# A change to a kernel

A Trainium2 kernel in raw Bass. Each change is traced through the code before it is run; then its result is given, and at the end why.

## The inputs

From the reference program:

~~~python
kernel_name = 'mk_decoder_postln_d1_seqx_r8_18f8ac'
~~~

The reference program's inputs, by name, type and shape:

~~~text
x: float32 [4, 256, 256]
ctx_1024: float32 [4, 256, 128]
L0_attn_wq: float32 [256, 256]
L0_attn_wk: float32 [256, 256]
L0_attn_wv: float32 [256, 256]
L0_attn_wo: float32 [256, 256]
L0_attn_rel_pos: float32 [127, 8]
L0_xattn_in_proj_w: float32 [256, 128]
L0_xattn_conv_w: float32 [256, 1, 4]
L0_xattn_conv_b: float32 [256]
L0_xattn_x_proj_w: float32 [40, 256]
L0_xattn_dt_proj_w: float32 [256, 8]
L0_xattn_dt_proj_b: float32 [256]
L0_xattn_A_log: float32 [256, 16]
L0_xattn_D: float32 [256]
L0_ffn_Wr: float32 [256, 4]
L0_ffn_br: float32 [4]
L0_ffn_Wg: float32 [4, 256, 1024]
L0_ffn_Wu: float32 [4, 256, 1024]
L0_ffn_Wd: float32 [4, 1024, 256]
~~~

## The kernel

This version passes the check below. Parts that the changes do not touch are left out, as marked.

~~~python
from contextlib import ExitStack
import concourse.bass as bass
from concourse import mybir
F32 = mybir.dt.float32
BF16 = mybir.dt.bfloat16
F16 = mybir.dt.float16
I32 = mybir.dt.int32
U32 = mybir.dt.uint32
ALU = mybir.AluOpType
ACT = mybir.ActivationFunctionType
AX = mybir.AxisListType
P = 128
BATCH, SEQ, DM = 4, 256, 256
TOK = BATCH * SEQ
TT = TOK // P
KT = DM // P
HEADS, DH = 32, 8
HALF = 512
DC = 128
STATES, TAPS, RANK = 16, 4, 8
# ... lines 21 to 24 left out
QUADS = HEADS // 4
VW = DH + 1
SPREAD = 2 * SEQ - 1
EXPERTS, DFF = 4, 1024
FT = DFF // P
SLOTS = TT + EXPERTS - 1
EPS = 1e-5
# ... lines 32 to 38 stand in the diff
    with ExitStack() as stack:
        def sb(name, shape, dt=F32):
            return stack.enter_context(nc.sbuf_tensor(name, shape, dt))
        def sem(name):
            return stack.enter_context(nc.semaphore(name))
        def dram(name, shape, dt):
            return nc.dram_tensor(name, shape, dt, kind="Internal").ap()
# ... lines 46 to 52 stand in the diff
        woT = sb("woT", [P, KT, DM])
        vaug = sb("vaug", [P, TT, HEADS, VW])
# ... lines 55 to 57 left out
        yT = sb("yT", [P, KT, TOK])
        wr_s = sb("wr_s", [P, KT, EXPERTS])
        br_s = sb("br_s", [P, EXPERTS])
        stats = sb("stats", [P, TT, 6])
        mv = sb("mv", [P, TT, 2])
        rstd = sb("rstd", [P, TT])
        nwt = sb("nwt", [P, TT])
        veps = sb("veps", [P, TT])
        ARENA = 41 * 1024
        arena = sb("arena", [P, ARENA])
        top = [0]
        def carve(cols, *shape, dt=F32, rows=P):
            a = arena[0:rows, top[0]:top[0] + cols]
            top[0] += cols
            assert top[0] <= ARENA, top[0]
            if dt != F32:
                a = a.bitcast(dt)
            if len(shape) == 2:
                a = a.rearrange("p (a b) -> p a b", a=shape[0])
            if len(shape) == 3:
                a = a.rearrange("p (a b c) -> p a b c", a=shape[0], b=shape[1])
            return a
        stacks = [carve(HEADS // 2 * SEQ // 2, HEADS // 2, SEQ, dt=BF16) for _ in range(4)]
        qst, kst = stacks[0::2], stacks[1::2]
        stacks_top = top[0]
        prob = [carve(4 * SEQ) for _ in range(4)]
        ctxS = [carve(QUADS * SEQ, QUADS, SEQ) for _ in range(2)]
        ctxn = carve(DM)
        ctxnT = carve(KT * P, KT, P)
        negm = [carve(2 * HEADS, 2, HEADS) for _ in range(2)]
# ... lines 88 to 93 stand in the diff
        wg_s = carve(EXPERTS * KT * DFF)
# ... lines 95 to 101 stand in the diff
        dtu = carve(KT * TOK, KT, TOK)
        bc3 = carve(TOK, 2, TOK, dt=BF16, rows=96)
        sel = carve(STATES * P // 2, STATES, P, dt=BF16, rows=96)
# ... lines 105 to 113 stand in the diff
        ctxT = carve(TOK)
        top[0] = stacks_top
# ... lines 116 to 129 left out
        assert top[0] <= weights_at - 256
        top[0] = weights_at
# ... lines 132 to 138 stand in the diff
        top[0] = weights_at
        spt = carve(KT * TOK, KT, TOK)
        top[0] = dtu_at
        wT = carve(3 * KT * DM, 3 * KT, DM)
        inw = carve(KT * DC, KT, DC)
        inwT = carve(DM)
        assert top[0] <= dtu_at + KT * TOK
# ... lines 146 to 158 stand in the diff
        gate_w = carve(TT)
        oh = carve(TT * EXPERTS, TT, EXPERTS)
# ... lines 161 to 165 left out
        thr = carve(TT)
# ... lines 167 to 170 left out
        ones32 = carve(32)
        pos = carve(TT)
        slot_no = carve(SLOTS)
        e_cmp = carve(SLOTS)
        e_of = carve(SLOTS)
        e_int = carve(SLOTS, dt=I32)
# ... lines 177 to 197 stand in the diff
        ld_w = sem("ld_w")
        ld_misc = sem("ld_misc")
        consts = sem("consts")
# ... lines 201 to 204 left out
        u_ready = sem("u_ready")
        split_ready = sem("split_ready")
# ... lines 207 to 212 stand in the diff
        da_ready = sem("da_ready")
        scanned = sem("scanned")
        prod_ready = sem("prod_ready")
        y_added = sem("y_added")
        pe_mark = sem("pe_mark")
        act_mark = sem("act_mark")
        dve_mark = sem("dve_mark")
# ... lines 220 to 226 stand in the diff
        diag_out = sem("diag_out")
        hank_in = sem("hank_in")
# ... lines 229 to 236 left out
        b_scores = sem("b_scores")
        p_ready = sem("p_ready")
        pv_done = sem("pv_done")
        pv_out = sem("pv_out")
        tail_pe = sem("tail_pe")
        tail_dve = sem("tail_dve")
# ... lines 243 to 265 stand in the diff
        ge_ready = sem("ge_ready")
        h_ready = sem("h_ready")
# ... lines 268 to 295 left out
        def _(sp):
# ... lines 297 to 335 left out
            def send_max(b):
                sp.wait_ge(m_ready, b + 1)
                for hh in range(2):
                    sp.dma_start(qst[b % 2][64 * hh + ROWS:64 * hh + ROWS + 1, :, :],
                                 negmT[16 * hh:16 * hh + 16, :]).then_inc(m_in, 16)
            for b in range(2):
                sp.wait_ge(ones_rows, b + 1)
# ... lines 343 to 345 left out
            sp.wait_ge(scan_in, 1)
            sp.wait_ge(split_ready, BATCH)
            def load_gate_up(dst, src, e):
# ... lines 349 to 372 stand in the diff
            g = nc.gpsimd
            order = [0]
            def link(ins):
                order[0] += 1
                ins.then_inc(pool_order, 1)
                pool.wait_ge(pool_order, order[0])
            link(g.memset(identf[:, :], 0.0))
            g.affine_select(out=identf[:, :], in_=identf[:, :], compare_op=ALU.not_equal, fill=1.0, base=0,
                            pattern=[[-1, P]], channel_multiplier=1).then_inc(consts, 1)
            g.memset(xpB, 0.0)
            g.memset(xpC, 0.0)
            g.memset(xin[:, :, :, 0:PAD], 0.0).then_inc(consts, 1)
            link(g.memset(flip[:, :], 0.0))
            g.affine_select(out=flip[:, :], in_=flip[:, :], compare_op=ALU.not_equal, fill=1.0, base=-(P - 1),
                            pattern=[[1, P]], channel_multiplier=1)
            link(g.memset(sel, 0.0))
            for k in range(3):
                link(g.affine_select(out=sel, in_=sel, compare_op=ALU.not_equal, fill=1.0, base=-32 * k,
                                     pattern=[[-1, STATES], [0, P]], channel_multiplier=1))
            g.memset(vaug[:, :, :, DH:VW], 1.0)
            link(g.memset(rows_s[:, :, :], 0.0))
            for buf in range(2):
                if buf:
                    pool.wait_ge(pe_fill, F_Q)
                for lo in (32, 96):
                    ins = g.memset(kst[buf][lo:lo + 32, :, :], 1.0)
                    link(ins)
# ... lines 400 to 405 stand in the diff
                    wait_evac(pool, F_C + b // 2)
                link(g.tensor_copy(bc3[:, :, cols], bcf[:, :, cols]))
                link(g.tensor_tensor(bcf[:, :, cols], bcf[:, :, cols], bc3[:, :, cols], ALU.subtract))
                link(g.tensor_copy(bc3[32:64, :, cols], bcf[32:64, :, cols]))
                link(g.tensor_copy(bc3[64:96, :, cols], bcf[64:96, :, cols]))
                link(g.tensor_tensor(bc3[64:96, :, cols], bcf[64:96, :, cols], bc3[64:96, :, cols], ALU.subtract))
# ... lines 412 to 447 stand in the diff
            def begin(j):
                if j >= 8:
                    wait_evac(pe, j - 8)
                return j % 8
            pe.wait_ge(consts, 1)
# ... lines 453 to 523 left out
            project_u(F_C, xpC, 96)
            wait_evac(pe, FILLS - 1)
# ... lines 526 to 532 stand in the diff
                    last = mm(ps[:, 4 + m % 2, i * SEQ:(i + 1) * SEQ], sel[:, n, :],
                              bc3[:, i, b * SEQ:(b + 1) * SEQ], start=True, stop=True)
                last.then_inc(bc_ready, 1)
            pe.wait_ge(hank_ready, 1)
            def scores_a(b, pair, qt, n):
                bank = n % 2
                hh, h0 = pair // 8, 2 * pair % 16
# ... lines 540 to 548 left out
            def scores_b(b, qd, kt, pr):
# ... lines 550 to 552 left out
                hh, h0 = qd // 4, 4 * qd % 16
# ... lines 554 to 577 left out
            def misc_begin():
                if misc[0]:
                    pe.wait_ge(tail_dve, misc[0])
                misc[0] += 1
            def turn_max(b):
                pe.wait_ge(a_max, 32 * (b + 1))
                misc_begin()
                for qt in range(KT):
                    last = nc.tensor.transpose(ps[0:HEADS, 7, qt * P:(qt + 1) * P], negm[b % 2][:, qt, :],
                                               identf[:, :])
                last.then_inc(tail_pe, 1)
            def tail(b, step):
                qt, k = step // 4, step % 4
                if k < 2:
                    pe.wait_ge(pv_out, QUADS * (b + 1) + 1)
                misc_begin()
                if k < 2:
                    for i in range(4):
                        last = nc.tensor.transpose(ps[:, 7, i * P:(i + 1) * P],
                                                   ctxS[b % 2][:, 4 * k + i, qt * P:(qt + 1) * P], identf[:, :])
                elif k == 2:
                    for i in range(KT):
                        last = nc.tensor.transpose(ps[:, 7, i * P:(i + 1) * P], ctxn[:, i * P:(i + 1) * P],
                                                   identf[:, :])
                else:
                    for i in range(KT):
# ... lines 604 to 609 stand in the diff
                    scores_a(*unit)
            turn_max(0)
            spread(0)
            for b in range(BATCH):
                pe.wait_ge(m_in, 32 * (b + 1))
                for qd in range(QUADS):
                    if qd in (0, 4) and b + 1 < BATCH:
                        pe.wait_ge(stack_in[(b + 1) % 2][qd // 4], 16 * 12 * ((b + 1) // 2 + 1))
                    for i in range(4):
# ... lines 619 to 622 left out
                            scores_a(*unit)
# ... lines 624 to 658 stand in the diff
            mm(ps[:, 5, 0:EXPERTS * TT], ltri, oh_cols, start=True, stop=True)
            mm(ps[:, 6, 0:EXPERTS * TT], ones_b, oh_cols, start=True, stop=True).then_inc(count_pe, 1)
# ... lines 661 to 680 stand in the diff
                            last = mm(ps[:, b0 + fh, :], xcur[:, k, :],
                                      w[:, bass.ds((e * KT + k) * DFF + fh * HALF, HALF)], start=(k == 0), stop=(k == KT - 1))
                last.then_inc(gu_done, 1)
            def turn_h(s):
                pe.wait_ge(h_ready, s + 1)
                for f in range(FT):
                    last = nc.tensor.transpose(ps[:, 4 + f // 4, (f % 4) * P:(f % 4 + 1) * P],
                                               hcur[:, f * P:(f + 1) * P], identf[:, :])
                last.then_inc(ht_pe, 1)
            def down(s, e):
                pe.wait_ge(ht_ready, s + 1)
                pe.wait_ge(z_ready, s + 1)
                for f in range(FT):
                    last = mm(ps[:, 6, 0:DM], hT[:, f, :], wd_s[:, bass.ds((e * FT + f) * DM, DM)], start=(f == 0),
                              stop=(f == FT - 1))
# ... lines 696 to 707 stand in the diff
            A = nc.scalar.activation
# ... lines 709 to 711 left out
            for j in range(2):
                bank = filled(F_CTX + j)
                A(ctxT[:, j * HALF:(j + 1) * HALF], ps[:, bank, :], ACT.Copy).then_inc(act_evac, 1)
            bank = filled(F_DTW)
            A(dtwT, ps[0:RANK, bank, 0:DM], ACT.Copy).then_inc(act_evac, 1)
            act.wait_ge(consts, 2)
# ... lines 718 to 756 left out
            for j in range(4):
                bank = filled(F_V + j)
                A(vaug[:, 2 * j:2 * j + 2, :, 0:DH].rearrange("p t h d -> p (t h) d"),
                  ps[:, bank, :].rearrange("p (h d) -> p h d", d=DH), ACT.Copy).then_inc(act_evac, 1)
            for i, f in enumerate((F_B, F_C)):
                for hf in range(2):
                    bank = filled(f + hf)
                    A(bcf[:, i, hf * HALF:(hf + 1) * HALF], ps[0:96, bank, :], ACT.Copy).then_inc(act_evac, 1)
            def decay(m):
                b, n = m // STATES, m % STATES
                act.wait_ge(scanned, m + 1 if m >= 4 else 4)
                for k in range(KT):
                    A(dA[m % 4][:, k, 1:SEQ], dts[:, k, b * SEQ + 1:(b + 1) * SEQ], ACT.Exp,
                      scale=acol[:, k, n:n + 1]).then_inc(da_ready, 1)
# ... lines 771 to 776 stand in the diff
                if slot >= 2:
# ... lines 778 to 817 stand in the diff
            put_hT(SLOTS - 1)
        @block.vector
        def _(dve):
            v = nc.vector
            order = [0]
            def link(ins):
                order[0] += 1
                ins.then_inc(dve_order, 1)
                dve.wait_ge(dve_order, order[0])
            R = RANK + 2 * STATES
            dve.wait_ge(consts, 2)
# ... lines 829 to 888 left out
            dve.sem_inc(pv_out, 1)
            dve.sem_inc(scan_in, 1)
            def inject(m):
                b = m // STATES
                dve.wait_ge(bc_ready, m + 1)
                v.tensor_tensor(dBu[m % 2], dtu[:, :, b * SEQ:(b + 1) * SEQ],
                                ps[:, 4 + m % 2, 0:SEQ].rearrange("p (o l) -> p o l", o=1)
                                .broadcast_to([P, KT, SEQ]), ALU.mult).then_inc(dbu_ready, 1)
            def scan(m):
                flat = "p k l -> p (k l)"
                dve.wait_ge(dbu_ready, m + 1)
                dve.wait_ge(da_ready, 2 * m + 2)
# ... lines 901 to 922 stand in the diff
                dve.wait_ge(tail_pe, misc[0])
            def put_max(b):
                misc_filled()
                if b:
                    dve.wait_ge(m_in, 32 * b)
                link(v.tensor_scalar_mul(negmT, ps[0:HEADS, 7, 0:SEQ], -1.0))
                dve.sem_inc(m_ready, 1)
                dve.sem_inc(tail_dve, 1)
            def tail(b, step):
                qt, k = step // 4, step % 4
                misc_filled()
                if k < 2:
                    quad = ps[:, 7, :].rearrange("p (h c) -> p h c", c=32)
                    link(v.reciprocal(rcp.rearrange("p (h o) -> p h o", o=1), quad[:, :, DH:VW]))
                    v.tensor_tensor(ctxn[:, k * P:(k + 1) * P].rearrange("p (h d) -> p h d", d=DH),
                                    quad[:, :, 0:DH],
                                    rcp.rearrange("p (h o) -> p h o", o=1).broadcast_to([P, 16, DH]),
                                    ALU.mult).then_inc(tail_dve, 1)
                elif k == 2:
                    v.tensor_copy(ctxnT.rearrange("p k t -> p (k t)"), ps[:, 7, 0:DM]).then_inc(tail_dve, 1)
                else:
                    t = 2 * b + qt
                    v.tensor_tensor(xres[:, t, :], xres[:, t, :], ps[:, 7, 0:DM], ALU.add).then_inc(tail_dve, 1)
# ... lines 946 to 951 stand in the diff
            put_max(0)
            for b in range(BATCH):
                for qd in range(QUADS):
                    for i in range(4):
# ... lines 956 to 958 left out
                        for unit in quarter(a_units(b + 1, qd), i):
# ... lines 960 to 1021 stand in the diff
            link(v.tensor_tensor(lg, lg, lmax3, ALU.subtract))
# ... lines 1023 to 1026 left out
                link(v.tensor_tensor(run, run, oh[:, :, e], ALU.max))
            dve.sem_inc(oh_ready, 1)
# ... lines 1029 to 1036 stand in the diff
            link(v.tensor_copy(total.rearrange("p e t -> p (e t)"), ps[:, 6, 0:EXPERTS * TT]))
            for e in range(EXPERTS):
# ... lines 1039 to 1053 left out
            for t in range(TT):
                v.tensor_scalar(onehot[t], iota16, pos[:, t:t + 1], None, ALU.is_equal).then_inc(hot_ready, 1)
            link(v.tensor_scalar(e_of, slot_no, tile0[:, 1:2], None, ALU.is_ge))
            for e in range(2, EXPERTS):
                link(v.scalar_tensor_tensor(out=e_of, in0=slot_no, scalar=tile0[:, e:e + 1], in1=e_of,
# ... lines 1059 to 1072 stand in the diff
                    ins.then_inc(row_order, 1)
# ... lines 1074 to 1080 stand in the diff
                step(v.bn_aggr(mv[:, 0, :], stats[:, 0, :]))
                dve.sem_inc(z_ready, 1)
# ... lines 1083 to 1089 left out
                v.tensor_scalar(row, zrow, mv[:, 0, 0:1], rs, ALU.subtract, ALU.mult).then_inc(row_ready, 1)
            dve.sem_inc(row_ready, 1)
# ... lines 1092 to 1117 left out
~~~

## The check

Each version is built for the chip and then run in the instruction-level simulator with its race detector on. The run must end, and the outputs must be finite and agree with the reference within bounds. A version can fail by a data race, a semaphore race, a deadlock, NaN or inf, wrong values, a read of memory that it has not written, or a refusal by the build. The simulator fills memory that was never written with NaN and refuses most reads of bytes that still belong to an earlier tile. The race detector takes semaphore waits and drains, with what follows from them, as order. Queue order serves between TensorE's matmuls and transposes, except in the row-tile case below; on another engine it does not order a compute instruction's write after an earlier compute instruction's read, whatever the distance. It also counts as data races, when nothing orders them, two engines on one PSUM bank and 32-partition quadrant, reads included; two matmuls from different row tiles of one tiling mode into one bank and quadrant; and two Pool instructions in which different Q7 cores both read or both write the same 16 partitions, the cores being counted from each operand's start partition. A wait on an engine's compute instruction covers its earlier compute instructions. Most reads of SBUF or PSUM bytes last written under another tensor's name are refused, padding included.

## Change 1, to the kernel above

~~~diff
--- before.py
+++ after.py
@@ -32,7 +32,6 @@
 LOG1P = [1.0, -0.499998927, 0.333297104, -0.249516159, 0.196632743, -0.152696669, 0.105436236, -0.0563736148,
          0.0195425283, -0.00317605701]
 RSQRT_SEED = 0x5F3759DF
-XW = DM + 4
 FAR = 2048
 def decoder_layer(nc, x, ctx_in, wq, wk, wv, wo, rel_pos, in_proj_w, conv_w, conv_b, x_proj_w, dt_proj_w,
                   dt_proj_b, A_log, D, Wr, br, Wg, Wu, Wd, out):
@@ -46,7 +45,7 @@
         diag_d = dram("diag_d", (1, SPREAD), F32)
         qp_d = [dram(f"qp{i}_d", (DM, TOK), BF16) for i in range(3)]
         kp_d = [dram(f"kp{i}_d", (DM, TOK), BF16) for i in range(3)]
-        x2_d = dram("x2_d", (TOK, XW), F32)
+        x2_d = dram("x2_d", (TOK, DM), F32)
         xres = sb("xres", [P, TT, DM])
         identf = sb("identf", [P, P])
         flip = sb("flip", [P, P], F16)
@@ -88,6 +87,7 @@
         negmT = carve(SEQ // 2, dt=BF16, rows=HEADS)
         rcp = carve(16)
         acol = carve(KT * STATES, KT, STATES)
+        lg = carve(TT * EXPERTS, TT, EXPERTS)
         weights_at = stacks_top + 4096 + 4096 + 1024
         assert top[0] <= weights_at
         top[0] = weights_at
@@ -95,7 +95,7 @@
         wu_s = carve(EXPERTS * KT * DFF)
         wd_s = carve(EXPERTS * FT * DM)
         weights_end = top[0]
-        late_at = weights_at + EXPERTS * KT * DFF + 2 * KT * DFF
+        late_at = weights_at + (EXPERTS + 1) * KT * DFF
         top[0] = late_at
         dts = carve(KT * TOK, KT, TOK)
         dtu_at = top[0]
@@ -105,9 +105,14 @@
         tiles_at = top[0]
         dA = [carve(HALF, KT, SEQ) for _ in range(4)]
         dBu = [carve(HALF, KT, SEQ) for _ in range(2)]
-        hst = [carve(HALF, KT, SEQ) for _ in range(2)]
-        prod = [carve(HALF, KT, SEQ) for _ in range(4)]
-        assert top[0] <= weights_end
+        hst = [carve(HALF, KT, SEQ) for _ in range(4)]
+        crow = [carve(SEQ) for _ in range(2)]
+        gate_at = weights_end - 3 * KT * SEQ
+        assert top[0] <= gate_at and gate_at >= weights_end - FT * DM
+        top[0] = gate_at
+        sg = carve(KT * SEQ, KT, SEQ)
+        gated = carve(KT * SEQ, KT, SEQ)
+        x2T = carve(KT * SEQ, KT, SEQ)
         top[0] = stacks_top // 2
         w_raw = carve(4 * KT * DM, 4 * KT, DM)
         ctx_tok = carve(TT * DC, TT, DC)
@@ -132,7 +137,6 @@
         xin = carve(KT * BATCH * PB, KT, BATCH, PB)
         u = carve(KT * TOK, KT, TOK)
         ta = carve(KT * TOK, KT, TOK)
-        tb = carve(KT * TOK, KT, TOK)
         bcf = carve(2 * TOK, 2, TOK, rows=96)
         dtlow = carve(TOK, rows=RANK)
         assert top[0] <= late_at
@@ -146,13 +150,9 @@
         top[0] = tiles_at
         rest = [carve(KT * TOK, KT, TOK) for _ in range(2)]
         xT = carve(KT * TOK, KT, TOK)
+        tb = carve(KT * TOK, KT, TOK)
         assert top[0] <= weights_end
         top[0] = 0
-        sg = carve(TT * DM, TT, DM)
-        gated = carve(TT * DM, TT, DM)
-        x2T = carve(KT * TOK, KT, TOK)
-        x2 = carve(TT * XW, TT, XW)
-        lg = carve(TT * EXPERTS, TT, EXPERTS)
         ex = carve(TT * EXPERTS, TT, EXPERTS)
         lmax = carve(TT)
         lsum = carve(TT)
@@ -177,21 +177,20 @@
         idx = carve(SLOTS, dt=U32)
         ltri = carve(P // 2, dt=BF16)
         ones_b = carve(P // 2, dt=BF16)
-        tokid = carve(TT, dt=F16)[:, 0:TT]
+        tokg = carve(2 * TT * 2, TT, 4, dt=F16)
+        gslot = carve(SLOTS)
         iota16 = carve(SLOTS * P // 2, dt=F16)
-        assert top[0] <= weights_at, (top[0], weights_at)
-        top[0] = 0
+        assert top[0] <= stacks_top // 2
+        top[0] = stacks_top // 2
         onehot = [carve(SLOTS * P // 2, dt=F16) for _ in range(TT)]
-        assert top[0] <= 3 * TT * DM
-        rows_s = sb("rows_s", [P, SLOTS, XW])
-        top[0] = 0
-        xsT = carve(KT * SLOTS * P, KT, SLOTS * P)
+        xrow = carve(DM)
         xcur = carve(KT * P, KT, P)
         ge = carve(DFF)
         hcur = carve(DFF)
         hT = carve(FT * P, FT, P)
         zrow = carve(DM)
         assert top[0] <= weights_at
+        rows_s = sb("rows_s", [P, SLOTS, DM])
         ps = stack.enter_context(nc.psum_tensor("ps", [P, 8, HALF], F32))
         ld_ctx = sem("ld_ctx")
         ld_x = sem("ld_x")
@@ -207,6 +206,8 @@
         dbu_ready = sem("dbu_ready")
         row_order = sem("row_order")
         sp_exp = sem("sp_exp")
+        c_ready = sem("c_ready")
+        hc_ready = sem("hc_ready")
         a_exp = sem("a_exp")
         scan_in = sem("scan_in")
         bc_ready = sem("bc_ready")
@@ -220,7 +221,6 @@
         dve_order = sem("dve_order")
         act_order = sem("act_order")
         pool_order = sem("pool_order")
-        mixer_done = sem("mixer_done")
         part_ready = [[sem(f"part_ready{n}{i}") for i in range(3)] for n in range(2)]
         part_out = [sem(f"part_out{i}") for i in range(3)]
         diag_ready = sem("diag_ready")
@@ -243,23 +243,19 @@
         x1_ready = sem("x1_ready")
         sg_ready = sem("sg_ready")
         gated_ready = sem("gated_ready")
-        back_pe = sem("back_pe")
         x2_ready = sem("x2_ready")
-        x2t_pe = sem("x2t_pe")
-        x2t_out = sem("x2t_out")
-        logit_pe = sem("logit_pe")
         logit_dve = sem("logit_dve")
         gate_exp = sem("gate_exp")
         oh_ready = sem("oh_ready")
         count_pe = sem("count_pe")
         hot_ready = sem("hot_ready")
         idx_pe = sem("idx_pe")
-        x2_full = sem("x2_full")
         x2_out = sem("x2_out")
         idx_ready = sem("idx_ready")
         rows_in = [sem(f"rows_in{s}") for s in range(SLOTS)]
-        xs_pe = sem("xs_pe")
-        xs_out = sem("xs_out")
+        xrow_ready = sem("xrow_ready")
+        xt_pe = sem("xt_pe")
+        last_wd = sem("last_wd")
         w_in = sem("w_in")
         xcur_ready = sem("xcur_ready")
         gu_done = sem("gu_done")
@@ -349,24 +345,33 @@
                 for k in range(KT):
                     sp.dma_start(dst[:, (e * KT + k) * DFF:(e * KT + k + 1) * DFF],
                                  src[e, k * P:(k + 1) * P, :]).then_inc(w_in, 16)
-            early = [(wg_s, Wg, e) for e in range(EXPERTS)] + [(wu_s, Wu, e) for e in range(2)]
+            early = [(wg_s, Wg, e) for e in range(EXPERTS)] + [(wu_s, Wu, 0)]
+            def load_down(e):
+                sp.dma_start(wd_s[:, e * FT * DM:(e + 1) * FT * DM].rearrange("p (k f) -> p k f", k=FT),
+                             Wd[e].rearrange("(k p) f -> p k f", p=P)).then_inc(w_in, 16)
+            def store_x2(b):
+                sp.wait_ge(x2_ready, b + 1)
+                sp.dma_start(x2_d.rearrange("(t p) c -> p t c", p=P)[:, 2 * b:2 * b + 2, :],
+                             xres[:, 2 * b:2 * b + 2, :]).then_inc(x2_out, 16)
             for b in range(BATCH):
                 for hh in range(2):
+                    if hh == 1 and b + 1 < BATCH:
+                        send_max(b + 1)
                     if b + 2 < BATCH:
                         sp.wait_ge(b_scores, 4 * (QUADS * b + 4 * (hh + 1)))
                         load_stack(b + 2, hh)
                     if early:
                         load_gate_up(*early.pop(0))
-                if b + 1 < BATCH:
-                    send_max(b + 1)
+                if b:
+                    store_x2(b - 1)
             sp.wait_ge(y_added, STATES * BATCH)
-            for e in range(2, EXPERTS):
+            for e in range(1, EXPERTS):
                 load_gate_up(wu_s, Wu, e)
-            for e in range(EXPERTS):
-                sp.dma_start(wd_s[:, e * FT * DM:(e + 1) * FT * DM].rearrange("p (k f) -> p k f", k=FT),
-                             Wd[e].rearrange("(k p) f -> p k f", p=P)).then_inc(w_in, 16)
-            sp.wait_ge(x2_full, 1)
-            sp.dma_start(x2_d.rearrange("(t p) c -> p t c", p=P), x2).then_inc(x2_out, 16)
+            for e in range(EXPERTS - 1):
+                load_down(e)
+            store_x2(BATCH - 1)
+            sp.wait_ge(oh_ready, 1)
+            load_down(EXPERTS - 1)
             sp.wait_ge(out_done, 16 * SLOTS)
         @block.gpsimd
         def _(pool):
@@ -400,6 +405,21 @@
                 pool.sem_inc(ones_rows, 1)
                 if buf == 0:
                     pool.sem_inc(consts, 1)
+            def routing_constants():
+                pool.wait_ge(b_scores, 4 * 3 * QUADS)
+                link(g.iota(thr, pattern=[[P, TT]], base=0, channel_multiplier=0,
+                            allow_small_or_imprecise_dtypes=True))
+                link(g.iota(slot_no, pattern=[[1, SLOTS]], base=0, channel_multiplier=0,
+                            allow_small_or_imprecise_dtypes=True))
+                link(g.iota(iota16, pattern=[[1, SLOTS * P]], base=0, channel_multiplier=0,
+                            allow_small_or_imprecise_dtypes=True))
+                link(g.iota(tokg[:, :, 0], pattern=[[P, TT]], base=-FAR, channel_multiplier=1,
+                            allow_small_or_imprecise_dtypes=True))
+                link(g.memset(ones32, 1.0))
+                link(g.memset(ones_b, 1.0))
+                link(g.memset(ltri, 1.0))
+                g.affine_select(out=ltri, in_=ltri, compare_op=ALU.is_gt, fill=0.0, base=0,
+                                pattern=[[1, P]], channel_multiplier=-1).then_inc(consts, 1)
             for b in range(BATCH):
                 cols = slice(b * SEQ, (b + 1) * SEQ)
                 if b % 2 == 0:
@@ -412,36 +432,49 @@
                 pool.sem_inc(split_ready, 1)
             for m in range(STATES * BATCH):
                 b = m // STATES
-                pool.wait_ge(prod_ready, m + 1)
+                if m == 3 * STATES + 8:
+                    routing_constants()
+                h = hst[m % 4]
+                pool.wait_ge(scanned, m + 5)
+                pool.wait_ge(c_ready, m + 1)
+                g.tensor_tensor(h, h, crow[m % 2].rearrange("p (o l) -> p o l", o=1).broadcast_to([P, KT, SEQ]),
+                                ALU.mult).then_inc(hc_ready, 1)
+                pool.wait_ge(hc_ready, m + 1)
                 y = yT[:, :, b * SEQ:(b + 1) * SEQ]
                 if m:
                     pool.wait_ge(y_added, m)
-                g.tensor_tensor(y, y, prod[m % 4], ALU.add).then_inc(y_added, 1)
-            pool.wait_ge(x1_ready, 1)
-            g.iota(thr, pattern=[[P, TT]], base=0, channel_multiplier=0, allow_small_or_imprecise_dtypes=True)
-            g.iota(slot_no, pattern=[[1, SLOTS]], base=0, channel_multiplier=0,
-                   allow_small_or_imprecise_dtypes=True)
-            g.iota(iota16, pattern=[[1, SLOTS * P]], base=0, channel_multiplier=0,
-                   allow_small_or_imprecise_dtypes=True)
-            g.iota(tokid, pattern=[[P, TT]], base=-FAR, channel_multiplier=1,
-                   allow_small_or_imprecise_dtypes=True)
-            g.memset(ones32, 1.0)
-            g.memset(ones_b, 1.0)
-            link(g.memset(ltri, 1.0))
-            g.affine_select(out=ltri, in_=ltri, compare_op=ALU.is_gt, fill=0.0, base=0,
-                            pattern=[[1, P]], channel_multiplier=-1).then_inc(consts, 1)
-            pool.wait_ge(x2_out, 16)
-            pool.wait_ge(idx_ready, 1)
-            for s in range(SLOTS):
+                g.tensor_tensor(y, y, h, ALU.add).then_inc(y_added, 1)
+            def gather(s):
                 g.indirect_dma_start(out=rows_s[:, s, :], out_offset=None, in_=x2_d,
                                      in_offset=bass.IndirectOffsetOnAxis(ap=idx[:, s:s + 1], axis=0),
                                      bounds_check=TOK - 1, oob_is_err=False).then_inc(rows_in[s], 16)
-            for s in range(SLOTS):
+            def hand_row(s):
+                pool.wait_ge(rows_in[s], 16)
+                if s:
+                    pool.wait_ge(xt_pe, s)
+                g.tensor_copy(xrow, rows_s[:, s, :]).then_inc(xrow_ready, 1)
+            def scatter(s):
                 pool.wait_ge(row_ready, s + 2)
                 g.indirect_dma_start(out=out.rearrange("b s d -> (b s) d"),
                                      out_offset=bass.IndirectOffsetOnAxis(ap=idx[:, s:s + 1], axis=0),
-                                     in_=rows_s[:, s, 0:DM], in_offset=None,
+                                     in_=rows_s[:, s, :], in_offset=None,
                                      bounds_check=TOK - 1, oob_is_err=False).then_inc(out_done, 16)
+            pool.wait_ge(x2_out, 16 * BATCH)
+            pool.wait_ge(idx_ready, 1)
+            for s in range(3):
+                gather(s)
+            hand_row(0)
+            for s in range(3, 7):
+                gather(s)
+            hand_row(1)
+            for s in range(7, SLOTS):
+                gather(s)
+            for s in range(2, SLOTS):
+                hand_row(s)
+                if s >= 3:
+                    scatter(s - 3)
+            for s in range(SLOTS - 3, SLOTS):
+                scatter(s)
         @block.tensor
         def _(pe):
             mm = nc.tensor.matmul
@@ -526,7 +559,8 @@
             def spread(m):
                 b, n = m // STATES, m % STATES
                 if m >= 2:
-                    pe.wait_ge(prod_ready, m - 1)
+                    pe.wait_ge(dbu_ready, m - 1)
+                    pe.wait_ge(c_ready, m - 1)
                 if n == 0:
                     pe.wait_ge(split_ready, b + 1)
                 for i in range(2):
@@ -604,6 +638,29 @@
                         last = mm(ps[:, 7, 0:DM], ctxnT[:, i, :], woT[:, i, :], start=(i == 0),
                                   stop=(i == KT - 1))
                 last.then_inc(tail_pe, 1)
+            def turn_back(b):
+                pe.wait_ge(gated_ready, b + 1)
+                misc_begin()
+                for i in range(4):
+                    lt, k = i // 2, i % 2
+                    last = nc.tensor.transpose(ps[:, 7, i * P:(i + 1) * P], gated[:, k, lt * P:(lt + 1) * P],
+                                               identf[:, :])
+                last.then_inc(tail_pe, 1)
+            def turn_x2(b):
+                pe.wait_ge(x2_ready, b + 1)
+                misc_begin()
+                for i in range(4):
+                    k, lt = i // 2, i % 2
+                    last = nc.tensor.transpose(ps[:, 7, i * P:(i + 1) * P], xres[:, 2 * b + lt, k * P:(k + 1) * P],
+                                               identf[:, :])
+                last.then_inc(tail_pe, 1)
+            def route(b):
+                misc_begin()
+                for lt in range(2):
+                    for k in range(KT):
+                        last = mm(ps[:, 7, lt * EXPERTS:(lt + 1) * EXPERTS], x2T[:, k, lt * P:(lt + 1) * P],
+                                  wr_s[:, k, :], start=(k == 0), stop=(k == KT - 1))
+                last.then_inc(tail_pe, 1)
             for hh in range(2):
                 pe.wait_ge(stack_in[0][hh], 16 * 12)
                 for unit in [u_ for qd in range(QUADS) for u_ in a_units(0, qd) if u_[1] // 8 == hh]:
@@ -624,35 +681,22 @@
                         scores_b(b, qd, i // 2, i % 2)
                         if i == 1 and (b or qd):
                             weigh(b - (qd == 0), (qd - 1) % QUADS)
-                    if qd == 7 and b + 1 < BATCH:
-                        turn_max(b + 1)
-                    if b and qd >= 1:
-                        for step in ([qd - 1] if qd < 7 else [6, 7]):
-                            tail(b - 1, step)
+                        if b and 1 <= qd <= 4 and i % 2 == 1:
+                            tail(b - 1, 2 * (qd - 1) + i // 2)
+                        if b and (qd, i) == (5, 3):
+                            turn_back(b - 1)
+                        if b and (qd, i) == (6, 3):
+                            turn_x2(b - 1)
+                        if b + 1 < BATCH and (qd, i) == (7, 1):
+                            turn_max(b + 1)
+                        if b and (qd, i) == (7, 3):
+                            route(b - 1)
             weigh(BATCH - 1, QUADS - 1)
             for step in range(8):
                 tail(BATCH - 1, step)
-            pe.wait_ge(gated_ready, 1)
-            for j in range(4):
-                for i in range(4):
-                    t, k = 2 * j + i // 2, i % 2
-                    b, lt = t // 2, t % 2
-                    last = nc.tensor.transpose(ps[:, j, i * P:(i + 1) * P],
-                                               gated[:, k * BATCH + b, lt * P:(lt + 1) * P], identf[:, :])
-                last.then_inc(back_pe, 1)
-            pe.wait_ge(x2_ready, 1)
-            for j in range(4):
-                for i in range(4):
-                    t = 4 * (j % 2) + i
-                    last = nc.tensor.transpose(ps[:, j, i * P:(i + 1) * P],
-                                               x2[:, t, (j // 2) * P:(j // 2 + 1) * P], identf[:, :])
-                last.then_inc(x2t_pe, 1)
-            pe.wait_ge(x2t_out, 4)
-            for t in range(TT):
-                for k in range(KT):
-                    last = mm(ps[:, 4, t * EXPERTS:(t + 1) * EXPERTS], x2T[:, k, t * P:(t + 1) * P], wr_s[:, k, :],
-                              start=(k == 0), stop=(k == KT - 1))
-            last.then_inc(logit_pe, 1)
+            turn_back(BATCH - 1)
+            turn_x2(BATCH - 1)
+            route(BATCH - 1)
             pe.wait_ge(oh_ready, 1)
             pe.wait_ge(consts, 4)
             oh_cols = ohb.rearrange("p e t -> p (e t)")
@@ -661,20 +705,18 @@
             pe.wait_ge(hot_ready, TT)
             for s in range(SLOTS):
                 for t in range(TT):
-                    last = mm(ps[:, 7, s:s + 1], onehot[t][:, s * P:(s + 1) * P], tokid[:, t:t + 1],
+                    last = mm(ps[:, 7, 4 * s:4 * s + 3], onehot[t][:, s * P:(s + 1) * P], tokg[:, t, 0:3],
                               start=(t == 0), stop=(t == TT - 1))
             last.then_inc(idx_pe, 1)
-            for j in range(2 * ((SLOTS + 3) // 4)):
-                k, s0 = j % 2, 4 * (j // 2)
-                for i in range(min(4, SLOTS - s0)):
-                    pe.wait_ge(rows_in[s0 + i], 16)
-                    last = nc.tensor.transpose(ps[:, j, i * P:(i + 1) * P],
-                                               rows_s[:, s0 + i, k * P:(k + 1) * P], identf[:, :])
-                last.then_inc(xs_pe, 1)
-            pe.wait_ge(xs_out, 6)
-            pe.wait_ge(w_in, 16 * 20)
+            def turn_x(s):
+                pe.wait_ge(xrow_ready, s + 1)
+                pe.wait_ge(xcur_ready, s + 1)
+                for k in range(KT):
+                    last = nc.tensor.transpose(ps[:, 7, k * P:(k + 1) * P], xrow[:, k * P:(k + 1) * P],
+                                               identf[:, :])
+                last.then_inc(xt_pe, 1)
             def gate_up(s, e):
-                pe.wait_ge(xcur_ready, s + 1)
+                pe.wait_ge(xcur_ready, s + 2)
                 for w, b0 in ((wg_s, 0), (wu_s, 2)):
                     for fh in range(2):
                         for k in range(KT):
@@ -696,12 +738,20 @@
                 last.then_inc(y_done, 1)
             def expert_of(s):
                 return pe.value_load(e_int[0:1, bass.ds(s, 1)], min_val=0, max_val=EXPERTS - 1)
+            pe.wait_ge(idx_ready, 1)
+            turn_x(0)
+            pe.wait_ge(w_in, 16 * 20)
             gate_up(0, expert_of(0))
+            turn_x(1)
             turn_h(0)
-            with pe.Fori(1, SLOTS) as s:
+            with pe.Fori(1, SLOTS - 1) as s:
                 gate_up(s, expert_of(s))
+                turn_x(s + 1)
                 down(s - 1, expert_of(s - 1))
                 turn_h(s)
+            gate_up(SLOTS - 1, expert_of(SLOTS - 1))
+            down(SLOTS - 2, expert_of(SLOTS - 2))
+            turn_h(SLOTS - 1)
             down(SLOTS - 1, expert_of(SLOTS - 1))
         @block.scalar
         def _(act):
@@ -771,6 +821,19 @@
             act.wait_ge(scan_in, 1)
             decay(0)
             decay(1)
+            def take_c(m):
+                act.wait_ge(bc_ready, m + 1)
+                if m >= 2:
+                    act.wait_ge(hc_ready, m - 1)
+                A(crow[m % 2], ps[:, 4 + m % 2, SEQ:2 * SEQ], ACT.Copy).then_inc(c_ready, 1)
+            def copy_context(n):
+                act.wait_ge(pv_done, n + 1)
+                if n >= 2 * QUADS and n % QUADS == 0:
+                    act.wait_ge(x1_ready, n // QUADS - 1)
+                A(ctxS[n // QUADS % 2][:, n % QUADS, :], ps[:, 6, 0:SEQ], ACT.Copy).then_inc(pv_out, 1)
+            def squash(b):
+                act.wait_ge(x1_ready, b + 1)
+                A(sg, xres[:, 2 * b:2 * b + 2, :], ACT.Tanh, scale=0.5).then_inc(sg_ready, 1)
             for n in range(4 * QUADS * BATCH):
                 slot, kt, pr = n // 4, n // 2 % 2, n % 2
                 act.wait_ge(b_scores, n + 1)
@@ -778,40 +841,37 @@
                     act.wait_ge(pv_done, slot - 1)
                 A(prob[2 * (slot % 2) + kt][:, pr * HALF:(pr + 1) * HALF], ps[:, 2 + n % 2, :],
                   ACT.Exp).then_inc(p_ready, 1)
-                if n % 2 == 0 and n // 2 + 2 < STATES * BATCH:
-                    decay(n // 2 + 2)
-            act.wait_ge(x1_ready, 1)
-            A(sg, xres[:, :, :], ACT.Silu).then_inc(sg_ready, 1)
-            for j in range(4):
-                act.wait_ge(x2t_pe, j + 1)
-                A(x2T[:, j // 2, (j % 2) * HALF:(j % 2 + 1) * HALF], ps[:, j, :], ACT.Copy).then_inc(x2t_out, 1)
+                if n % 2 == 0:
+                    take_c(n // 2)
+                    if n // 2 + 2 < STATES * BATCH:
+                        decay(n // 2 + 2)
+                if n % 4 == 1 and slot:
+                    copy_context(slot - 1)
+                if slot // QUADS and slot % QUADS == 5 and n % 4 == 0:
+                    squash(slot // QUADS - 1)
+            copy_context(QUADS * BATCH - 1)
+            squash(BATCH - 1)
             act.wait_ge(logit_dve, 1)
             A(ex, lg, ACT.Exp).then_inc(gate_exp, 1)
-            for j in range(2 * ((SLOTS + 3) // 4)):
-                k, s0 = j % 2, 4 * (j // 2)
-                w = min(4, SLOTS - s0) * P
-                act.wait_ge(xs_pe, j + 1)
-                A(xsT[:, k, s0 * P:s0 * P + w], ps[:, j, 0:w], ACT.Copy).then_inc(xs_out, 1)
-            act.wait_ge(xs_out, 6)
             def take_x(s):
-                A(xcur, xsT[:, :, bass.ds(s * P, P)], ACT.Copy).then_inc(xcur_ready, 1)
+                act.wait_ge(xt_pe, s + 1)
+                act.wait_ge(gu_done, s + 1)
+                A(xcur.rearrange("p k t -> p (k t)"), ps[:, 7, 0:DM], ACT.Copy).then_inc(xcur_ready, 1)
             def silu_gate(s):
-                act.wait_ge(gu_done, s + 1)
+                act.wait_ge(gu_done, s + 2)
                 A(ge, ps[:, 0:2, :].rearrange("p b c -> p (b c)"), ACT.Silu).then_inc(ge_ready, 1)
             def put_hT(s):
                 act.wait_ge(ht_pe, s + 1)
                 A(hT.rearrange("p f t -> p (f t)"), ps[:, 4:6, :].rearrange("p b c -> p (b c)"),
                   ACT.Copy).then_inc(ht_ready, 1)
+            act.sem_inc(xcur_ready, 1)
+            act.sem_inc(gu_done, 1)
             take_x(0)
             silu_gate(0)
-            act.wait_ge(gu_done, 1)
-            act.sem_inc(act_mark, 1)
             take_x(1)
             put_hT(0)
             with act.Fori(1, SLOTS - 1) as s:
                 silu_gate(s)
-                act.wait_ge(gu_done, s + 1)
-                act.sem_inc(act_mark, 1)
                 take_x(s + 1)
                 put_hT(s)
             silu_gate(SLOTS - 1)
@@ -901,22 +961,11 @@
                 v.tensor_tensor_scan(out=hst[m % 2].rearrange(flat), data0=dA[m % 4].rearrange(flat),
                                      data1=dBu[m % 2].rearrange(flat), initial=0.0, op0=ALU.mult,
                                      op1=ALU.add).then_inc(scanned, 1)
-            def read_out(m):
-                dve.wait_ge(scanned, m + 5)
-                if m >= 4:
-                    dve.wait_ge(y_added, m - 3)
-                v.tensor_tensor(prod[m % 4], hst[m % 2],
-                                ps[:, 4 + m % 2, SEQ:2 * SEQ].rearrange("p (o l) -> p o l", o=1)
-                                .broadcast_to([P, KT, SEQ]), ALU.mult).then_inc(prod_ready, 1)
             def maxima(b, pair, qt, n):
                 dve.wait_ge(a_scores, n + 1)
                 v.tensor_reduce(negm[b % 2][:, qt, 2 * pair:2 * pair + 2],
                                 ps[:, n % 2, :].rearrange("p (h k) -> p h k", h=2), axis=AX.X,
                                 op=ALU.max).then_inc(a_max, 1)
-            def copy_context(b, qd):
-                n = QUADS * b + qd
-                dve.wait_ge(pv_done, n + 1)
-                v.tensor_copy(ctxS[b % 2][:, qd, :], ps[:, 6, 0:SEQ]).then_inc(pv_out, 1)
             misc = [0]
             def misc_filled():
                 misc[0] += 1
@@ -946,6 +995,51 @@
                     dve.wait_ge(tail_dve, misc[0])
                     link(v.bn_stats(stats[:, t, :], xres[:, t, :]))
                     link(v.bn_aggr(mv[:, t, :], stats[:, t, :]))
+            def normalise(b):
+                two = slice(2 * b, 2 * b + 2)
+                vb, rb, wb = veps[:, two], rstd[:, two], nwt[:, two]
+                link(v.tensor_scalar_add(vb, mv[:, two, 1], EPS))
+                link(v.tensor_scalar(rb.bitcast(I32), vb.bitcast(I32), 1, None, ALU.logical_shift_right))
+                link(v.tensor_scalar(rb.bitcast(I32), rb.bitcast(I32), -1.0, float(RSQRT_SEED), ALU.mult, ALU.add))
+                link(v.tensor_scalar_mul(vb, vb, -0.5))
+                for _ in range(3):
+                    link(v.tensor_tensor(wb, rb, rb, ALU.mult))
+                    link(v.tensor_tensor(wb, wb, vb, ALU.mult))
+                    link(v.scalar_tensor_tensor(out=rb, in0=wb, scalar=1.5, in1=rb, op0=ALU.add, op1=ALU.mult))
+                for t in (2 * b, 2 * b + 1):
+                    ins = v.tensor_scalar(xres[:, t, :], xres[:, t, :], mv[:, t, 0:1], rstd[:, t:t + 1],
+                                          ALU.subtract, ALU.mult)
+                link(ins)
+            def finish_x1(b):
+                normalise(b)
+                dve.sem_inc(x1_ready, 1)
+            def gate(b):
+                dve.wait_ge(sg_ready, b + 1)
+                dve.wait_ge(y_added, STATES * (b + 1))
+                link(v.scalar_tensor_tensor(out=sg, in0=sg, scalar=1.0, in1=xres[:, 2 * b:2 * b + 2, :], op0=ALU.add,
+                                            op1=ALU.mult))
+                v.scalar_tensor_tensor(out=gated, in0=sg, scalar=0.5, in1=yT[:, :, b * SEQ:(b + 1) * SEQ],
+                                       op0=ALU.mult, op1=ALU.mult).then_inc(gated_ready, 1)
+            def finish_x2(b):
+                misc_filled()
+                both = xres[:, 2 * b:2 * b + 2, :].rearrange("p t d -> p (t d)")
+                link(v.tensor_tensor(both, both, ps[:, 7, :], ALU.add))
+                dve.sem_inc(tail_dve, 1)
+                for t in (2 * b, 2 * b + 1):
+                    link(v.bn_stats(stats[:, t, :], xres[:, t, :]))
+                for t in (2 * b, 2 * b + 1):
+                    link(v.bn_aggr(mv[:, t, :], stats[:, t, :]))
+                normalise(b)
+                dve.sem_inc(x2_ready, 1)
+            def put_x2(b):
+                misc_filled()
+                v.tensor_copy(x2T.rearrange("p k t -> p (k t)"), ps[:, 7, :]).then_inc(tail_dve, 1)
+            def put_logits(b):
+                misc_filled()
+                v.tensor_tensor(lg[:, 2 * b:2 * b + 2, :],
+                                ps[:, 7, 0:2 * EXPERTS].rearrange("p (t e) -> p t e", e=EXPERTS),
+                                br_s[:, :].rearrange("p (o e) -> p o e", o=1).broadcast_to([P, 2, EXPERTS]),
+                                ALU.add).then_inc(tail_dve, 1)
             for qd in range(QUADS):
                 for unit in a_units(0, qd):
                     maxima(*unit)
@@ -960,62 +1054,28 @@
                             maxima(*unit)
                         if i % 2 == 0:
                             scan(m)
-                        else:
-                            read_out(m)
-                        if i == 1 and (b or qd):
-                            copy_context(b - (qd == 0), (qd - 1) % QUADS)
-                    if qd == 7 and b + 1 < BATCH:
-                        put_max(b + 1)
-                    if b and qd >= 1:
-                        for step in ([qd - 1] if qd < 7 else [6, 7]):
-                            tail(b - 1, step)
-            copy_context(BATCH - 1, QUADS - 1)
+                        if b and 1 <= qd <= 4 and i % 2 == 1:
+                            tail(b - 1, 2 * (qd - 1) + i // 2)
+                        if b and (qd, i) == (4, 3):
+                            finish_x1(b - 1)
+                        if b and (qd, i) == (5, 1):
+                            gate(b - 1)
+                        if b and (qd, i) == (6, 0):
+                            finish_x2(b - 1)
+                        if b and (qd, i) == (7, 0):
+                            put_x2(b - 1)
+                        if b + 1 < BATCH and (qd, i) == (7, 1):
+                            put_max(b + 1)
+                        if b and (qd, i) == (7, 3):
+                            put_logits(b - 1)
             for step in range(8):
                 tail(BATCH - 1, step)
-            def inverse_root():
-                link(v.tensor_scalar_add(veps[:, :], mv[:, :, 1], EPS))
-                link(v.tensor_scalar(rstd[:, :].bitcast(I32), veps[:, :].bitcast(I32), 1, None,
-                                     ALU.logical_shift_right))
-                link(v.tensor_scalar(rstd[:, :].bitcast(I32), rstd[:, :].bitcast(I32), -1.0, float(RSQRT_SEED),
-                                     ALU.mult, ALU.add))
-                link(v.tensor_scalar_mul(veps[:, :], veps[:, :], -0.5))
-                for _ in range(3):
-                    link(v.tensor_tensor(nwt[:, :], rstd[:, :], rstd[:, :], ALU.mult))
-                    link(v.tensor_tensor(nwt[:, :], nwt[:, :], veps[:, :], ALU.mult))
-                    link(v.scalar_tensor_tensor(out=rstd[:, :], in0=nwt[:, :], scalar=1.5, in1=rstd[:, :],
-                                                op0=ALU.add, op1=ALU.mult))
-            def normalise(dst):
-                inverse_root()
-                for t in range(TT):
-                    link(v.tensor_scalar(dst(t), xres[:, t, :], mv[:, t, 0:1], rstd[:, t:t + 1], ALU.subtract,
-                                         ALU.mult))
-            normalise(lambda t: xres[:, t, :])
-            dve.sem_inc(x1_ready, 1)
-            dve.wait_ge(sg_ready, 1)
-            dve.wait_ge(y_added, STATES * BATCH)
-            for k in range(KT):
-                ins = v.tensor_tensor(gated[:, k * BATCH:(k + 1) * BATCH, :],
-                                      sg.rearrange("p (b k) l -> p k b l", k=KT)[:, k],
-                                      yT[:, k, :].rearrange("p (b l) -> p b l", b=BATCH), ALU.mult)
-                link(ins)
-            dve.sem_inc(gated_ready, 1)
-            for j in range(4):
-                dve.wait_ge(back_pe, j + 1)
-                link(v.tensor_tensor(xres[:, 2 * j:2 * j + 2, :].rearrange("p t d -> p (t d)"),
-                                     xres[:, 2 * j:2 * j + 2, :].rearrange("p t d -> p (t d)"), ps[:, j, :],
-                                     ALU.add))
-                for t in (2 * j, 2 * j + 1):
-                    v.bn_stats(stats[:, t, :], xres[:, t, :])
-                link(v.memset(nwt[:, 0:1], 0.0))
-                for t in (2 * j, 2 * j + 1):
-                    link(v.bn_aggr(mv[:, t, :], stats[:, t, :]))
-            link(v.memset(x2, 0.0))
-            normalise(lambda t: x2[:, t, 0:DM])
-            dve.sem_inc(x2_ready, 1)
-            dve.wait_ge(logit_pe, 1)
-            link(v.tensor_tensor(lg, ps[:, 4, 0:TT * EXPERTS].rearrange("p (t e) -> p t e", e=EXPERTS),
-                                 br_s[:, :].rearrange("p (o e) -> p o e", o=1).broadcast_to([P, TT, EXPERTS]),
-                                 ALU.add))
+            finish_x1(BATCH - 1)
+            gate(BATCH - 1)
+            finish_x2(BATCH - 1)
+            put_x2(BATCH - 1)
+            put_logits(BATCH - 1)
+            dve.wait_ge(tail_dve, misc[0])
             link(v.tensor_reduce(lmax, lg, axis=AX.X, op=ALU.max))
             lmax3 = lmax.rearrange("p (t o) -> p t o", o=1).broadcast_to([P, TT, EXPERTS])
             link(v.tensor_tensor(oh, lg, lmax3, ALU.is_ge))
@@ -1029,8 +1089,8 @@
             dve.wait_ge(gate_exp, 1)
             link(v.tensor_reduce(lsum, ex, axis=AX.X, op=ALU.add))
             link(v.reciprocal(gate_w, lsum))
-            link(v.tensor_copy(x2[:, :, DM:DM + 1], gate_w.rearrange("p (t o) -> p t o", o=1)))
-            dve.sem_inc(x2_full, 1)
+            link(v.tensor_copy(tokg[:, :, 1], gate_w))
+            link(v.tensor_tensor(tokg[:, :, 2], gate_w, tokg[:, :, 1], ALU.subtract))
             dve.wait_ge(count_pe, 1)
             dve.wait_ge(consts, 4)
             v.tensor_copy(within.rearrange("p e t -> p (e t)"), ps[:, 5, 0:EXPERTS * TT])
@@ -1059,14 +1119,16 @@
                                             op0=ALU.is_ge, op1=ALU.add))
             link(v.tensor_copy(e_int, e_of))
             dve.wait_ge(idx_pe, 1)
-            link(v.tensor_scalar_add(idx, ps[:, 7, 0:SLOTS], float(FAR)))
+            found = ps[:, 7, 0:4 * SLOTS].rearrange("p (s c) -> p s c", c=4)
+            link(v.tensor_scalar_add(idx, found[:, :, 0], float(FAR)))
+            link(v.tensor_copy(gslot, found[:, :, 1]))
+            link(v.tensor_tensor(gslot, gslot, found[:, :, 2], ALU.add))
             dve.sem_inc(idx_ready, 1)
             def make_h(s):
                 dve.wait_ge(ge_ready, s + 1)
                 v.tensor_tensor(hcur, ge, ps[:, 2:4, :].rearrange("p b c -> p (b c)"), ALU.mult).then_inc(h_ready, 1)
             def finish_rows(s):
-                row = rows_s[:, bass.ds(s, 1), 0:DM].rearrange("p o d -> p (o d)")
-                gate = rows_s[:, bass.ds(s, 1), DM:DM + 1].rearrange("p o d -> p (o d)")
+                row = rows_s[:, bass.ds(s, 1), :].rearrange("p o d -> p (o d)")
                 at = [ROW_STEPS * s]
                 def step(ins):
                     at[0] = at[0] + 1
@@ -1074,7 +1136,7 @@
                     dve.wait_ge(row_order, at[0])
                 dve.wait_ge(row_ready, s + 1)
                 dve.wait_ge(y_done, s + 1)
-                step(v.scalar_tensor_tensor(out=zrow, in0=ps[:, 6, 0:DM], scalar=gate, in1=row, op0=ALU.mult,
+                step(v.scalar_tensor_tensor(out=zrow, in0=ps[:, 6, 0:DM], scalar=gslot[:, bass.ds(s, 1)], in1=row, op0=ALU.mult,
                                             op1=ALU.add))
                 step(v.bn_stats(stats[:, 0, :], zrow))
                 dve.sem_inc(dve_mark, 1)
~~~

### Trace

1. Hunks in order.
- Constants and x2_d: XW goes, x2_d becomes (TOK, DM), and rows_s loses the gate column.
- Arena: lg moves beside acol, and late_at keeps its value. hst grows from 2 to 4 buffers, prod goes, crow[2] appears. sg, gated and x2T shrink to one batch at gate_at. tb moves behind xT.
- Routing area: tokg [P,8,·] replaces tokid, gslot is new, xrow replaces xsT.
- Semaphores: c_ready, hc_ready, xrow_ready and xt_pe are added; mixer_done, back_pe, x2t_*, logit_pe and xs_* are removed.
- SP: store_x2 per batch, earlier send_max, load_down split.
- Pool: multiplies h by crow in place, adds to y, hosts routing_constants, and hands rows over one at a time.
- PE: spread waits on dbu_ready and c_ready. tail, turn_back, turn_x2, route and turn_max run inside the loop on bank 7. turn_x is new.
- ACT: take_c, copy_context, squash, take_x from PSUM.
- DVE: read_out is removed; normalise, gate, finish_x2, put_x2 and put_logits run per batch. finish_rows uses gslot.

2. Arena sum in columns.
- stacks end at 8192, prob at 12288, ctxS at 16384, ctxn and ctxnT at 16896, negm at 17024, negmT at 17152, rcp at 17168, acol at 17200, lg at 17232. weights_at is 17408.
- wg_s ends at 25600, wu_s at 33792, wd_s at 41984, which equals ARENA (41 * 1024).
- late_at = 17408 + 5*2048 = 27648. dts ends at 29696, dtu at 31744, bc3 at 32768, sel at 33792 = tiles_at.
- dA ends at 35840, dBu at 36864, hst at 38912, crow at 39424. gate_at = 41984 - 1536 = 40448, above 39424 and above 39936. Both asserts hold.
- rest ends at 37888, xT at 39936, tb at 41984, within weights_end.

3. Do weight loads overwrite live tiles? The fifth early load is wu expert 0, 25600 to 27648, ending at late_at. wu 1..3 and wd 0..2 (to 39936) follow `sp.wait_ge(y_added, STATES * BATCH)`. The last Pool add comes after the last scan, take_c and spread, so dts, dtu, sel, dA and crow are finished. wd 3 covers 39936 to 41984, which holds sg, gated and x2T. It waits for oh_ready, which follows route through put_logits. These loads are ordered.

4. tokg: 32 columns bitcast to fp16 give 64 elements. With a=8 the shape is [P,8,8], and columns 0, 1 and 2 are used. Column 0 is written by Pool's iota and columns 1 and 2 by DVE before hot_ready. `tokg[:, t, 0:3]` is fully written. Each `4 * s` group in bank 7 finishes before the next one starts, so the cleared bits of a following start=True do no harm. Column 4s+3 is never read.

5. The state tiles: who writes hst and who reads it? The writer is an unchanged line, `v.tensor_tensor_scan(out=hst[m % 2].rearrange(flat), data0=dA[m % 4]...`. The reader and rewriter on Pool is `h = hst[m % 4]`, followed by `g.tensor_tensor(h, h, crow[m % 2]...)` and `g.tensor_tensor(y, y, h, ALU.add)`.
- m = 0: scan writes hst[0], Pool takes hst[0]. Agrees.
- m = 1: hst[1] on both sides. Agrees.
- m = 2: scan writes hst[0], Pool takes hst[2], columns 37888 to 38400. The bytes there are leftovers of the arena's xT area, under the same tensor name, so no name refusal is evident. The data are not state 2.
- m = 3 has the same mismatch, and m = 63 pairs scan into hst[1] with a Pool read of hst[3].
Half of the terms of y are therefore wrong.

6. Does anything hold scan(2) back until Pool has finished with hst[0]? scan's only waits are `dve.wait_ge(dbu_ready, m + 1)` and `dve.wait_ge(da_ready, 2 * m + 2)`: values 3 and 6 for m = 2.
- dbu_ready 3 comes from inject(2), which needs bc_ready 3, from spread(2).
- spread(2) waits for dbu_ready 1 and c_ready 1. c_ready 1 comes from take_c(0), which waits only for bc_ready 1, since its hc_ready wait begins at m = 2.
- da_ready 6 is decay(2), after take_c(0) on ACT and `act.wait_ge(scanned, ... 4)`.
None of these chains passes through hc_ready or y_added. Pool's m = 0 pass starts after scanned 5 and c_ready 1, reads and rewrites hst[0], then reads it again in the add. scan(2) writes the same bytes with no order in either direction. The removed read_out carried the waits that tied the output side to y_added; nothing in scan replaces them. This is a data race between DVE and Pool.
- Middle trip, m = 20: decay(20) follows take_c(18), which waits for hc_ready 17, so Pool's multiply 16 is finished. But scan(18) writes hst[0] as well, and Pool's m = 16 add, which reads hst[0], remains unordered with it. The race persists.

7. Is the PSUM bank of bc shared safely? inject(m) on DVE reads `ps[:, 4 + m % 2, 0:SEQ]` after bc_ready m+1. take_c(m) on ACT reads `ps[:, 4 + m % 2, SEQ:2 * SEQ]`, also after bc_ready m+1 and, from m = 2, hc_ready m-1. For m = 0 both read bank 4 on all quadrants, with neither waiting for the other: take_c has no dbu_ready wait and inject has no c_ready wait. Disjoint columns do not help. The Trainium skill's page on PSUM, the Partial Sum Buffer, says that a ScalarE read with a VectorE read on one bank and quadrant raises a collision, and the check counts such reads. This is a second race, present from the first state.

8. Remaining places.
- copy_context on ACT: ctxS of batch b-2 was last read by PE's tail steps. For b >= 2 the `x1_ready` wait of n // QUADS - 1 covers that through DVE's tail_dve waits.
- turn_max at (7, 1) waits for `a_max, 32 * (b + 1)`. Whether all score units of the next batch have been issued by then depends on a_units and quarter, which are left out. If they have not, PE would stop at the end of batch 0, well after state 2.
- turn_x(s) waits for xrow_ready s+1 and xcur_ready s+1, and take_x waits for xt_pe s+1. hand_row waits for xt_pe s before rewriting xrow. With xcur_ready and gu_done each seeded by one, the first trips proceed.
- gslot as the scalar operand of finish_rows is an fp32 [P,1] slice in SBUF, written before idx_ready. It is legal.

9. Weighing. Two unordered pairs stand at the very start of the scan phase on every schedule: ACT and DVE reading PSUM bank 4 or 5 together, and scan(2) writing hst[0] while Pool still owns it. The index mismatch would also give wrong sums, but only at the final comparison. The possible stop at turn_max comes later and rests on unseen lines. The forecast is a data race reported first.

Verdict before the run: it fails with a data race (chance of passing: 2 in 100).

### Result

The version failed with a data race.

~~~text
PsumBankConflict: PSUM bank conflict (core 0): Activation READ(ps) and the earlier DVE READ(ps) both use PSUM bank 4, partitions 0-31, and nothing orders them: the earlier instruction is DVE instruction #98 and engine Activation is only synchronized with DVE instructions through #97.
Prior Instruction I-5032 : DVE TensorTensor wait:S[bc_ready]>=1 out=[dt.float32@arena_set+35840:[[41984, 128], [1, 512]]] in=[dt.float32@arena_set+29696:[[41984, 128], [1024, 2], [1, 256]], dt.float32@ps_set+2048:[[4096, 128], [0, 2], [1, 256]]] op=AluOpType.mult  update:S[dbu_ready]++1
Current Instruction I-3977 : ACT Activation wait:S[bc_ready]>=1 out=[dt.float32@arena_set+38912:[[41984, 128], [1, 256]]] in=[dt.float32@ps_set+2304:[[4096, 128], [1, 256]], 0, 1, 0] func=ActivationFunctionType.Copy  update:S[c_ready]++1
~~~

## Trying a fix

Step 7 found the reported pair: DVE I-5032 is `inject(0)`, writing dBu[0] at 35840; ACT I-3977 is `take_c(0)`, writing crow[0] at 38912. Both read bank 4. Steps 5 and 6 give the `hst` index and reuse.

~~~diff
--- before.py
+++ after.py
@@ -823,4 +823,5 @@
             decay(1)
             def take_c(m):
+                act.wait_ge(dbu_ready, m + 1)
                 act.wait_ge(bc_ready, m + 1)
                 if m >= 2:
@@ -952,4 +953,6 @@
                 b = m // STATES
                 dve.wait_ge(bc_ready, m + 1)
+                if m >= 2:
+                    dve.wait_ge(scanned, m + 3)
                 v.tensor_tensor(dBu[m % 2], dtu[:, :, b * SEQ:(b + 1) * SEQ],
                                 ps[:, 4 + m % 2, 0:SEQ].rearrange("p (o l) -> p o l", o=1)
@@ -958,6 +961,9 @@
                 flat = "p k l -> p (k l)"
                 dve.wait_ge(dbu_ready, m + 1)
+                dve.wait_ge(scanned, m + 4)
+                if m >= 4:
+                    dve.wait_ge(y_added, m - 3)
                 dve.wait_ge(da_ready, 2 * m + 2)
-                v.tensor_tensor_scan(out=hst[m % 2].rearrange(flat), data0=dA[m % 4].rearrange(flat),
+                v.tensor_tensor_scan(out=hst[m % 4].rearrange(flat), data0=dA[m % 4].rearrange(flat),
                                      data1=dBu[m % 2].rearrange(flat), initial=0.0, op0=ALU.mult,
                                      op1=ALU.add).then_inc(scanned, 1)
~~~

The `dbu_ready` wait puts `take_c` after `inject` on each bank; four `hst` tiles now match Pool, and `y_added` m - 3 frees each one. With four seeds, `scanned` m + 3 and m + 4 count through `scan(m - 2)` and `scan(m - 1)`. No new cycle shows in the printed lines. The main risk is `turn_max` at (7, 1), whose 32 maxima per batch rest on the left-out `quarter`. A pass is moderately likely. Chance of passing: 60 in 100.

The patched version passed the check.

The pass confirms the cure and leaves no stop at `turn_max`; it was not run on a chip. The patch orders more than the fault needs. `scan(m)` and `scan(m - 1)` share no tile, so the `scanned` wait in `scan` orders a pair that needs no order. With the new wait, `take_c` needs no `bc_ready` wait, nor `spread` its `dbu_ready` wait.

## Why change 1 failed

The stated check and the Trainium skill's PSUM page decide it: a common wait on the producing matmul orders neither reader after the other. Before the change `inject` and `read_out` both read the bank from DVE, so these two reads shared one engine; the change moved the C half to ACT. A run on a chip would be harmed if the reads overlap: the page reports the error and wrong data.

The trace in hindsight. The forecast of a data race was right, and step 7 decided it. Step 1 is false in "late_at keeps its value": it falls from 17408 + 8192 + 4096 = 29696 to 27648, the value that step 2 itself uses. The code bears out the second fault of steps 5 and 6, but no run showed its effect alone. In step 8 the wait that carries PE's reads of ctxS to DVE is `dve.wait_ge(tail_pe, misc[0])`, not a `tail_dve` wait. Step 8 left `turn_max` open on the left-out `a_units` and `quarter`; the patched version, with `turn_max` unchanged, ran to its end.

To carry over. When one of two reads of a PSUM bank and quadrant moves to another engine, look for a wait, or a chain of waits, from one reader to the other: a shared wait on the producer does not order them, and disjoint columns do not separate them.
